# A change to a kernel

A Trainium2 kernel in raw Bass. Each change is traced through the code before it is run; then its result is given, and at the end why.

## The inputs

From the reference program:

~~~python
kernel_name = 'mk_adaln_d2_jaxref_r4_bd1af2'
~~~

The reference program's inputs, by name, type and shape:

~~~text
L0_attn_x: float32 [1, 4096, 256]
L0_attn_norm1_w: float32 [256]
L0_attn_Wq: float32 [256, 256]
L0_attn_Wk: float32 [256, 256]
L0_attn_Wv: float32 [256, 256]
L0_attn_beta_w: float32 [256, 1]
L0_attn_beta_b: float32 [1]
L0_attn_Wo: float32 [256, 256]
L0_attn_alpha_logit: float32 [256]
L0_attn_norm2_w: float32 [256]
L0_attn_w_gate: float32 [256, 512]
L0_attn_w_up: float32 [256, 512]
L0_attn_w_down: float32 [512, 256]
L0_ffn_router_W: float32 [2, 256, 6]
L0_ffn_router_b: float32 [2, 6]
L0_ffn_gate_bias: float32 [2, 6]
L0_ffn_exp_Wup: float32 [6, 256, 256]
L0_ffn_exp_bup: float32 [6, 256]
L0_ffn_exp_Wg: float32 [6, 256, 256]
L0_ffn_exp_bg: float32 [6, 256]
L0_ffn_exp_Wdown: float32 [6, 256, 256]
L0_ffn_exp_bdown: float32 [6, 256]
L0_ffn_share_Wup: float32 [256, 512]
L0_ffn_share_bup: float32 [512]
L0_ffn_share_Wg: float32 [256, 256]
L0_ffn_share_bg: float32 [256]
L0_ffn_share_Wdown: float32 [256, 256]
L0_ffn_share_bdown: float32 [256]
L0_ffn_norm_w: float32 [2, 256]
L0_c: float32 [1, 256]
L0_wmod: float32 [256, 1536]
L1_attn_beta: float32 [16]
L1_attn_Wq: float32 [256, 256]
L1_attn_bq: float32 [256]
L1_attn_Wk: float32 [256, 256]
L1_attn_bk: float32 [256]
L1_attn_Wv: float32 [256, 256]
L1_attn_bv: float32 [256]
L1_attn_Wo: float32 [256, 256]
L1_attn_bo: float32 [256]
L1_ffn_norm_weight: float32 [256]
L1_ffn_gate_w: float32 [8, 256]
L1_ffn_w1: float32 [8, 512, 256]
L1_ffn_b1: float32 [8, 512]
L1_ffn_w2: float32 [8, 256, 512]
L1_ffn_b2: float32 [8, 256]
L1_c: float32 [1, 256]
L1_wmod: float32 [256, 1536]
~~~

## The kernel

This version passes the check below. Parts that the changes do not touch are left out, as marked.

~~~python
import concourse.bass as bass
from concourse import mybir
from contextlib import ExitStack
F32, F32R, I32, BF16 = mybir.dt.float32, mybir.dt.float32r, mybir.dt.int32, mybir.dt.bfloat16
ALU, ACT = mybir.AluOpType, mybir.ActivationFunctionType
AX = mybir.AxisListType
P = 128
N, D = 4096, 256
KD = D // P
NT = N // P
TB = 512
NB = N // TB
CT = TB // P
HID = 2 * D
KH = HID // P
E0, NS, R0 = 6, 2, 2
U0 = NS + E0
# ... lines 18 to 38 left out
for _name, _w in (("norm_w", R0 * D), ("rb", R0 * E0), ("gb", R0 * E0), ("beta_b", 1)):
# ... lines 40 to 44 left out
NBB, NBD = blocks_of(E0), blocks_of(E1)
NQB, NQD = NBB * QB, NBD * QB
STEPS, LB, WM = 2 * NB + NBB, 2 + NBB, KD * D
# ... lines 48 to 63 left out
    def __init__(self, sem, per=1, credit=0):
        self.sem, self.per, self.credit = sem, per, credit
    def at(self, t, k=None):
        return t * self.per + (self.credit + (self.per if k is None else k))
# ... lines 68 to 71 left out
        self.sem, self.base, self.n = sem, 0, 0
    def loop(self, t, per):
        self.before, self.base, self.n, self.per = self.base + self.n, self.base + self.n + t * per, 0, per
# ... lines 75 to 88 left out
def three(pe, out, lhs, rhs, first=True, last=True):
    n, of = 0, 3 * len(lhs)
    for (lh, ll), (rh, rl) in zip(lhs, rhs):
        for a, b in ((lh, rh), (lh, rl), (ll, rh)):
            ins = pe.matmul(out, a, b, start=first and n == 0, stop=last and n == of - 1)
            n += 1
    return ins
# ... lines 96 to 127 left out
def modulation_vector(v, b, s, link, layer):
# ... lines 129 to 132 left out
    for j in (GA, GB):
# ... lines 134 to 139 left out
        last = v.scalar_tensor_tensor(b.mods[layer][:, j, :], b.gate_sign[layer][:, :], -1.0, b.mods[layer][:, j, :], ALU.add, ALU.mult)
# ... lines 141 to 166 left out
GATE_BANKS, UP_BANKS = (0, 7, 5, 6), (6, 4, 0, 7)
def a_tensor(pe, b, s):
    B = b.bank
# ... lines 170 to 180 left out
    def keys(t):
        pe.wait_ge(s.hT_hi.sem, s.hT_hi.at(t))
        pe.wait_ge(s.hT_lo.sem, s.hT_lo.at(t))
        for c in range(CT):
            three(pe, B[KEY_BANKS[c]][:, 0:WK], [h(k, c * P, P) for k in range(KD)], [W("wk", k, 0, WK) for k in range(KD)]).then_inc(s.k_ps.sem, 1)
    def values(t):
        for o in range(KD):
            three(pe, B[o][:, :], [W("wv", k, o * P, P) for k in range(KD)], [h(k) for k in range(KD)]).then_inc(s.v_ps.sem, 1)
    def queries(t):
        for o in range(KD):
            three(pe, B[4 + o][:, :], [W("wq", k, o * P, P) for k in range(KD)], [h(k) for k in range(KD)]).then_inc(s.q_ps.sem, 1)
# ... lines 192 to 221 left out
    def gate(t, o):
        three(pe, B[GATE_BANKS[o]][:, :], [W("w_gate", k, o * P, P) for k in range(KD)],
              [(b.h2T_hi[:, k, :], b.h2T_lo[:, k, :]) for k in range(KD)]).then_inc(s.gate_ps.sem, 1)
    def up(t, o):
        three(pe, B[UP_BANKS[o]][:, :], [W("w_up", k, o * P, P) for k in range(KD)],
              [(b.h2T_hi[:, k, :], b.h2T_lo[:, k, :]) for k in range(KD)]).then_inc(s.up_ps.sem, 1)
    def down(t, c):
# ... lines 229 to 231 left out
        ins = three(pe, B[4 + c // 2][:, (c % 2) * D:(c % 2 + 1) * D], [(b.mm_hi[:, k, chunk(c)], b.mm_lo[:, k, chunk(c)]) for k in range(KH)],
# ... lines 233 to 235 left out
    def early(t):
        pe.wait_ge(s.h2T_hi.sem, s.h2T_hi.at(t))
        pe.wait_ge(s.h2T_lo.sem, s.h2T_lo.at(t))
        gate(t, 0)
        up(t, 0)
    def between(t, l, second):
        if l <= 3:
            if second:
                if l == 2:
                    pe.wait_ge(s.sg.sem, s.sg.at(t, 1))
                if l == 3:
                    pe.wait_ge(s.sg.sem, s.sg.at(t, 2))
                up(t, l)
            else:
                if l == 3:
                    pe.wait_ge(s.mm_lo.sem, s.mm_lo.at(t, 1))
                gate(t, l)
        elif 2 * l - 9 + second in range(CT):
            down(t, 2 * l - 9 + second)
    def block(t, more, behind, last):
# ... lines 256 to 313 left out
        for c in range(CT):
            ins = three(pe, B[4 + c // 2][:, (c % 2) * D:(c % 2 + 1) * D], [(b.oT_hi[:, k, chunk(c)], b.oT_lo[:, k, chunk(c)]) for k in range(KD)],
# ... lines 316 to 344 left out
def a_scalar(act, b, s):
    B = b.bank
# ... lines 347 to 375 left out
    def silu(t, o):
        act.wait_ge(s.gate_ps.sem, s.gate_ps.at(t, o + 1))
        act.activation(b.sg[:, o, :], B[GATE_BANKS[o]][:, :], ACT.Silu).then_inc(s.sg.sem, 1)
# ... lines 379 to 381 left out
    def block(t, more, behind, last):
# ... lines 383 to 406 left out
        if more:
            keys(t + 1, b.sg)
# ... lines 409 to 444 left out
def a_vector(v, b, s, link):
    B = b.bank
# ... lines 447 to 488 left out
    def product(t, o):
        v.wait_ge(s.sg.sem, s.sg.at(t, o + 1))
        v.wait_ge(s.up_ps.sem, s.up_ps.at(t, o + 1))
        up = B[UP_BANKS[o]][:, :]
        v.tensor_tensor(up, up, b.sg[:, o, :], ALU.mult).then_inc(s.mm.sem, 1)
# ... lines 494 to 500 left out
    def block(t, more, behind, last):
# ... lines 502 to 534 left out
        for c in range(CT):
            v.wait_ge(s.dm_ps.sem, s.dm_ps.at(t, c + 1))
            v.wait_ge(s.m.sem, s.m.at(t, c))
            old, new = b.m[c % 2], b.m[1 - c % 2]
            v.tensor_tensor(new.rearrange("p k n -> p (k n)"), old.rearrange("p k n -> p (k n)"), B[7][:, :], ALU.add).then_inc(s.m.sem, 1)
# ... lines 540 to 642 left out
def routing_vector(v, b, s, link, kind):
    E = E1 if kind == "D" else E0
    g = b.logits[:, :, 0:E]
# ... lines 646 to 648 left out
    if kind == "D":
        v.tensor_copy(z, g).then_inc(link.sem, 1)
        v.wait_ge(link.sem, link.next())
    else:
        row = ROW["gb"] + (kind == "B1") * E0
        v.tensor_tensor(z, g, mid(b.rows[:, row:row + E0], NT), ALU.add).then_inc(link.sem, 1)
        v.wait_ge(link.sem, link.next())
    for pick, gate in ((one, ga), (two, gb)):
# ... lines 657 to 675 left out
        v.tensor_reduce(gate, t, AX.X, ALU.add).then_inc(link.sem, 1)
        v.wait_ge(link.sem, link.next())
    v.tensor_tensor(top, ga, gb, ALU.max).then_inc(link.sem, 1)
    v.wait_ge(link.sem, link.next())
    v.tensor_tensor(ga, ga, top, ALU.subtract).then_inc(link.sem, 1)
    v.wait_ge(link.sem, link.next())
    v.tensor_tensor(gb, gb, top, ALU.subtract).then_inc(s.gates[kind].sem, 1)
    v.wait_ge(s.gate_exp[kind].sem, s.gate_exp[kind].at(0))
    v.tensor_tensor(top, ga, gb, ALU.add).then_inc(link.sem, 1)
    v.wait_ge(link.sem, link.next())
    v.reciprocal(top, top).then_inc(link.sem, 1)
    v.wait_ge(link.sem, link.next())
    v.tensor_tensor(ga, ga, top, ALU.mult).then_inc(link.sem, 1)
    v.wait_ge(link.sem, link.next())
    v.tensor_tensor(gb, gb, top, ALU.mult).then_inc(link.sem, 1)
    v.wait_ge(link.sem, link.next())
def routing_scalar(act, b, s, kind):
    act.wait_ge(s.gates[kind].sem, s.gates[kind].at(0))
    act.activation(b.r_ga[:, :], b.r_ga[:, :], ACT.Exp).then_inc(s.gate_exp[kind].sem, 1)
    act.activation(b.r_gb[:, :], b.r_gb[:, :], ACT.Exp).then_inc(s.gate_exp[kind].sem, 1)
class Step:
    def __init__(self, i, kind, n, load, fresh, before):
        self.i, self.kind, self.n, self.load, self.fresh, self.before = i, kind, n, load, fresh, before
        self.dense = kind != "sort"
        self.par, self.unit, self.k = i % 2, {"new": 0, "old": 1}.get(kind), n % NBB
class Round:
    def __init__(self, rnd):
        self.rnd, self.first, self.count = rnd, rnd * STEPS, STEPS
        order = [("new", t) for t in range(NB)] + [("old", t) for t in range(NB)] + [("sort", k) for k in range(NBB)]
        self.steps, users = [], {}
        for j, (kind, n) in enumerate(order):
            load = {"new": 0, "old": 1}.get(kind, 2 + n)
            i = self.first + j
            self.steps.append(Step(i, kind, rnd * (NBB if kind == "sort" else NB) + n, rnd * LB + load, load not in users, users.get(load - 2)))
            users[load] = i
    def at(self, j):
        return self.steps[j] if 0 <= j < self.count else None
def turn_steps(rnd):
    turn = Round(rnd)
    for j in range(-1, turn.count):
        yield j, turn.at(j), turn.at(j + 1), turn.at(j + 2)
def tile_of(b, t, c=None):
    t = t % NB
    return b.x[:, t * CT * D:(t + 1) * CT * D] if c is None else b.x[:, (t * CT + c) * D:(t * CT + c + 1) * D]
def rows_of(dram, t):
    return dram[t * TB:(t + 1) * TB, :].rearrange("(c p) n -> p c n", p=P)
def by_chunk(tile):
    return tile.rearrange("p (c n) -> p c n", c=CT)
def b_bias(b, st, which, o):
    if st.dense:
        return b.bias_cols[:, st.unit, which * KD + o:which * KD + o + 1]
    return b.w_cols[st.n % 3][:, which * KD + o:which * KD + o + 1]
def b_sync(sp, b, s, r, d, dram, rnd):
    q0, t0, expert = rnd * LB, rnd * NB, {0: slice(0, 1), 1: slice(1, 2)}
# ... lines 730 to 736 stand in the diff
        if q < 2:
            sp.wait_ge(r.folded.sem, r.folded.at(q))
            sp.dma_start(b.w_raw[q][:, WM:2 * WM], b.up_turned[:, q, :]).then_inc(r.loaded[q % 2].sem, 16)
        else:
            sp.dma_start(b.w_raw[q % 2][:, WM:2 * WM], dram.folded[expert[n], :, :].squeeze(0)).then_inc(r.loaded[q % 2].sem, 16)
    def last_mat(n):
        q = q0 + n
        if q >= 2:
            sp.wait_ge(r.wd_lo.sem, r.wd_lo.at(q - 2))
        sp.dma_start(b.w_raw[q % 2][:, 2 * WM:3 * WM], d["units0"][expert[n], :, WM:2 * WM].squeeze(0)).then_inc(r.loaded_d[q % 2].sem, 16)
    def biases(n):
        kg = rnd * NBB + n - 2
        if kg >= 3:
            sp.wait_ge(r.o.sem, r.o.at(first_sort(kg - 3)))
        sp.dma_start(b.w_cols[kg % 3][:, :], dram.bias_cols[expert[n], :, :].squeeze(0)).then_inc(r.biased[kg % 3].sem, 16)
        sp.dma_start(b.w_b2[kg % 3][:, :], d["bdown0"][expert[n], :, :].squeeze(0)).then_inc(r.biased[kg % 3].sem, 16)
    for n in range(2):
        first_mats(n)
        last_mat(n)
    if rnd == 0:
        sp.wait_ge(r.folded.sem, r.folded.at(U0 - 1))
        sp.dma_start(dram.folded.rearrange("e p n -> p e n"), b.up_turned[:, :, :]).then_inc(r.fold_kept.sem, 16)
        sp.wait_ge(r.bias_folded.sem, r.bias_folded.at(0))
        sp.dma_start(dram.bias_cols.rearrange("e p n -> p e n"), b.bias_cols[:, :, :]).then_inc(r.fold_kept.sem, 16)
    if rnd == 1:
        for par in range(2):
            sp.wait_ge(r.scattered[par].sem, r.scattered[par].at((NBB - 1 - par) // 2))
        fetch_sync(sp, b, r, dram.kept[0], 0)
        fetch_sync(sp, b, r, dram.kept[0], 1)
    for t in range(NB):
        sp.wait_ge(r.h.sem, r.h.at(t0 + t))
        if t >= 2:
            sp.wait_ge(r.row_kept[t % 2].sem, r.row_kept[t % 2].at((t0 + t) // 2 - 1))
        sp.dma_start(rows_of(dram.rows[rnd], t), by_chunk(tile_of(b, t))).then_inc(r.row_kept[t % 2].sem, 16)
        if rnd == 1 and t + 2 < NB:
            fetch_sync(sp, b, r, dram.kept[0], t + 2)
    for par in range(2):
        sp.wait_ge(r.row_kept[par].sem, r.row_kept[par].at(rnd * (NB // 2) + NB // 2 - 1))
    if rnd == 0:
        sp.wait_ge(r.fold_kept.sem, r.fold_kept.at(0))
    for t in range(NB):
        if t >= 4:
            sp.wait_ge(r.gT_ps.sem, r.gT_ps.at(rnd * STEPS + NB + t - 4))
        elif rnd == 1:
            sp.wait_ge(r.ss.sem, r.ss.at(NB - 1))
        sp.dma_start(b.got[:, t % 4, :, :], rows_of(dram.rows[rnd], t)).then_inc(r.reloaded[t % 4].sem, 16)
    sp.wait_ge(r.expert.sem, r.expert.at(rnd))
    for n in range(2, LB + 1):
        if n < LB:
            first_mats(n)
        if n >= 3:
            last_mat(n - 1)
            biases(n - 1)
def first_sort(kg):
    return (kg // NBB) * STEPS + 2 * NB + kg % NBB
# ... lines 792 to 801 left out
    sp.dma_start(b.gate_raw[:, 1:, :], d["gate0"][1:].rearrange("e p n -> p e n")).then_inc(r.fold_in[1].sem, 16)
def fold_tensor(pe, b, r):
    B = b.bank
    gate = lambda u: b.gate_raw[:, max(u - NS + 1, 0), :]
    for u in range(U0):
        if u in (0, NS):
            pe.wait_ge(r.fold_in[u // NS].sem, r.fold_in[u // NS].at(0))
        if u >= len(FOLD_BANKS):
            pe.wait_ge(r.folded.sem, r.folded.at(u - len(FOLD_BANKS)))
        for o in range(KD):
            for k in range(KD):
                ins = pe.matmul(B[FOLD_BANKS[u % len(FOLD_BANKS)]][:, o * D:(o + 1) * D], b.up_turned[:, u, k * D + o * P:k * D + (o + 1) * P],
                                gate(u)[:, k * D:(k + 1) * D], start=k == 0, stop=k == KD - 1)
        ins.then_inc(r.fold_ps.sem, 1)
    pe.wait_ge(r.folded.sem, r.folded.at(FOLD_BANKS.index(FOLD_BIAS_BANK)))
    for u in range(U0):
        for o in range(KD):
            for k in range(KD):
                col = COL["bup"] + u * KD + k
                ins = pe.matmul(B[FOLD_BIAS_BANK][:, u * KD + o:u * KD + o + 1], gate(u)[:, k * D + o * P:k * D + (o + 1) * P], b.cols[:, col:col + 1], start=k == 0, stop=k == KD - 1)
    ins.then_inc(r.fold_ps.sem, 1)
    pe.wait_ge(r.folded.sem, r.folded.at(U0 - 1))
    pe.wait_ge(r.bias_folded.sem, r.bias_folded.at(0))
def fold_scalar(act, b, r):
    for u in range(U0):
        act.wait_ge(r.fold_ps.sem, r.fold_ps.at(u))
        act.activation(b.up_turned[:, u, :], b.bank[FOLD_BANKS[u % len(FOLD_BANKS)]][:, :], ACT.Copy).then_inc(r.folded.sem, 1)
def fold_vector(v, b, r):
    by_unit = lambda name: b.cols[:, COL[name]:COL[name] + U0 * KD].rearrange("p (e k) -> p e k", e=U0)
    v.wait_ge(r.fold_ps.sem, r.fold_ps.at(U0))
    v.tensor_copy(b.bias_cols[:, :, 0:KD], by_unit("bup"))
    v.tensor_tensor(b.bias_cols[:, :, KD:2 * KD], b.bank[FOLD_BIAS_BANK][:, 0:U0 * KD].rearrange("p (e k) -> p e k", e=U0), by_unit("bg"), ALU.add).then_inc(r.bias_folded.sem, 1)
def b_tensor(pe, b, s, r, rnd):
    B = b.bank
    part = lambda st, mat, k, c0, w: tuple(x[st.load % 2][:, mat * KD + k, c0:c0 + w] for x in (b.w_hi, b.w_lo))
    def turn(st):
        if st.kind == "new":
            pe.wait_ge(r.h.sem, r.h.at(st.n))
            src = lambda c, f: tile_of(b, st.n, c)[:, f * P:(f + 1) * P]
        elif st.kind == "old":
            t = st.n % NB
            pe.wait_ge(r.reloaded[t % 4].sem, r.reloaded[t % 4].at(rnd * 2 + t // 4))
            src = lambda c, f: b.got[:, t % 4, c, f * P:(f + 1) * P]
        else:
            pe.wait_ge(r.gathered[st.n % 4].sem, r.gathered[st.n % 4].at(st.n // 4))
            src = lambda c, f: b.got[:, st.n % 4, c, f * P:(f + 1) * P]
        if st.i > rnd * STEPS:
            pe.wait_ge(r.gT_lo.sem, r.gT_lo.at(st.i - 1))
            if st.kind == "new":
                pe.wait_ge(r.hT.sem, r.hT.at(st.n - 1))
        for f in range(KD):
            for c in range(QB):
                ins = pe.transpose(B[6 + f][:, c * P:(c + 1) * P], src(c, f), b.ident)
            ins.then_inc(r.gT_ps.sem, 1)
# ... lines 856 to 885 stand in the diff
            pe.wait_ge(r.wd_lo.sem, r.wd_lo.at(st.load))
        if st.i > rnd * STEPS:
            pe.wait_ge(r.o.sem, r.o.at(st.i - 1))
        for c in range(CT):
            out = B[4 + c // 2][:, (c % 2) * D:(c % 2 + 1) * D]
            ins = three(pe, out, [(b.m_hi[st.par][:, k, c * P:(c + 1) * P], b.m_lo[st.par][:, k, c * P:(c + 1) * P]) for k in range(KD)],
                        [part(st, 2, k, 0, D) for k in range(KD)], last=not st.dense)
            if st.dense:
                ins = pe.matmul(out, b.ones_r[:, :], b.bias_all[:, :], start=False, stop=True)
            if c % 2:
                ins.then_inc(r.down_ps.sem, 1)
    def counts():
        pe.wait_ge(r.picked.sem, r.picked.at(rnd))
        flat_picked = b.picked.rearrange("p e t -> p (e t)")
        pe.matmul(B[6][:, 0:E0 * NT], b.before, flat_picked, start=True, stop=True)
        pe.matmul(B[6][:, E0 * NT:2 * E0 * NT], b.every, flat_picked, start=True, stop=True).then_inc(r.counted.sem, 1)
    def inverse(j):
        pe.wait_ge(r.hot_in.sem, r.hot_in.at(4 * rnd + j))
        pe.wait_ge(r.hot_turn.sem, r.hot_turn.at(4 * rnd + j))
        pe.wait_ge(r.hot_part.sem, r.hot_part.at(4 * rnd + j))
        for col in range(COLS // 4):
            ins = pe.matmul(B[6][:, 0:2 * NQB], b.hot_in[:, col, :], b.hot_id[:, col, :, :].rearrange("p a q -> p (a q)"), start=col == 0, stop=col == COLS // 4 - 1)
        ins.then_inc(r.inverse.sem, 1)
    for j, now, after, third in turn_steps(rnd):
        if now is None:
# ... lines 911 to 917 stand in the diff
            if INVERT_AT < j <= INVERT_AT + 4:
# ... lines 919 to 925 stand in the diff
            logits(third)
        if j == COUNT_AT:
            pe.wait_ge(r.gT_lo.sem, r.gT_lo.at(third.i))
            counts()
        if INVERT_AT <= j < INVERT_AT + 4:
            pe.wait_ge(r.gT_lo.sem, r.gT_lo.at(third.i))
            inverse(j - INVERT_AT)
def b_scalar(act, b, s, r, rnd):
    B = b.bank
    def rounded(sig, done, st, lo, hi):
        loaded = r.loaded_d if lo == 2 * WM else r.loaded
        act.wait_ge(loaded[st.load % 2].sem, loaded[st.load % 2].at(st.load // 2))
        if st.before is not None:
            act.wait_ge(done.sem, done.at(st.before))
        elif st.load >= 2:
            act.wait_ge(done.sem, done.at(rnd * STEPS - 1))
        act.activation(b.w_hi_flat[st.load % 2][:, lo:hi], b.w_raw[st.load % 2][:, lo:hi], ACT.Copy).then_inc(sig.sem, 1)
    def up_weights(st):
        rounded(r.wu_hi, r.up_ps, st, 0, WM)
    def gate_weights(st):
        rounded(r.wg_hi, r.gate_ps, st, WM, 2 * WM)
    def down_weights(st):
        rounded(r.wd_hi, r.down_ps, st, 2 * WM, 3 * WM)
    def taken(st):
# ... lines 950 to 956 stand in the diff
                    act.wait_ge(r.logit_ps.sem, r.logit_ps.at(st.n - 1))
                act.activation(b.p_hT[:, f, :], B[6 + f][:, :], ACT.Copy).then_inc(r.hT.sem, 1)
    def gated(st):
        for o in range(KD):
            act.wait_ge(r.gate_ps.sem, r.gate_ps.at(st.i, o + 1))
            if o == 0 and not st.dense:
                act.wait_ge(r.biased[st.n % 3].sem, r.biased[st.n % 3].at(st.n // 3))
# ... lines 964 to 969 stand in the diff
                act.wait_ge(r.down_ps.sem, r.down_ps.at(st.i - 2))
            act.activation(b.m_hi[st.par][:, o, :], b.gs[:, o, :], ACT.Copy).then_inc(r.m_hi.sem, 1)
    def hot_part(j):
        act.wait_ge(r.hot_at.sem, r.hot_at.at(4 * rnd + j))
        act.activation(b.hot_id[:, :, 1, :], b.hot_at[:, :, :], ACT.Copy, scale=b.disp[:, DISP["p1"]]).then_inc(r.hot_part.sem, 1)
    if rnd == 1:
        weigh_scalar(act, b, r, 0, 0)
        weigh_scalar(act, b, r, 0, 1)
        square_scalar(act, b, r, 0, 0)
        weigh_scalar(act, b, r, 0, 2)
# ... lines 980 to 996 stand in the diff
            square_scalar(act, b, r, 0, j + 3)
            if j + 4 < NB:
                weigh_scalar(act, b, r, 0, j + 4)
        if j == ROUTE_AT:
            routing_scalar(act, b, s, ("B0", "B1")[rnd])
        if INVERT_AT <= j < INVERT_AT + 4:
            hot_part(j - INVERT_AT)
def back_of(b, group, t):
    return b.close_back[t % CLOSE_BUFS] if group else b.back[t % 2]
def weigh_scalar(act, b, r, group, t):
    back = back_of(b, group, t)
    if group == 0:
        act.wait_ge(r.fetched[t % 2].sem, r.fetched[t % 2].at(t // 2))
    else:
        act.wait_ge(r.closing[t].sem, r.closing[t].at(0))
    for c in range(CT):
        act.activation(back[:, 0, c, :], back[:, 0, c, :], ACT.Copy, scale=b.r_ga[:, t * CT + c:t * CT + c + 1]).then_inc(r.weighed.sem, 1)
def square_scalar(act, b, r, group, t):
    f = group * NB + t
    act.wait_ge(r.added.sem, r.added.at(f))
    if f >= 2:
        act.wait_ge(r.rs.sem, r.rs.at(NB + f - 2))
    for c in range(CT):
        act.activation(back_of(b, group, t)[:, 1, c, :], tile_of(b, t, c), ACT.Square, accum_out=b.p_ss[t % 2][:, c:c + 1]).then_inc(r.ss.sem, 1)
def mix_vector(v, b, r, group, t):
    f, back = group * NB + t, back_of(b, group, t)
    for c in range(CT):
        v.wait_ge(r.weighed.sem, r.weighed.at(f, c + 1))
        v.scalar_tensor_tensor(back[:, 0, c, :], back[:, 1, c, :], b.r_gb[:, t * CT + c:t * CT + c + 1], back[:, 0, c, :], ALU.mult, ALU.add).then_inc(r.mixed.sem, 1)
    v.wait_ge(r.mixed.sem, r.mixed.at(f))
    v.tensor_tensor(tile_of(b, t), tile_of(b, t), flat(back[:, 0, :, :]), ALU.add).then_inc(r.added.sem, 1)
def rms_gpsimd(g, b, r, group, t):
    f, par = group * NB + t, t % 2
    g.wait_ge(r.ss.sem, r.ss.at(f))
    absorb(g, b, par)
    g.tensor_scalar(b.p_rs[par][:, :], b.p_ss[par][:, :], 1.0 / D, RMS_EPS, ALU.mult, ALU.add).then_inc(r.var.sem, 1)
    g.wait_ge(r.var.sem, r.var.at(NB + f))
    g.tensor_tensor(b.p_rs[par][:, :], b.p_rs[par][:, :], b.neg_half[:, 0:CT], ALU.pow).then_inc(r.rs.sem, 1)
def b_vector(v, b, s, link, r, rnd):
    B = b.bank
    f32 = lambda ap: ap.bitcast(F32)
    def stats(t):
        par = t % 2
        for c in range(CT):
            v.bn_stats(b.p_stats[par][:, c, :], tile_of(b, t, c)).then_inc(r.stats.sem, 1)
        v.wait_ge(r.stats.sem, r.stats.at(t))
        absorb(v, b, par)
        for c in range(CT):
            v.bn_aggr(b.p_mv[par][:, c, :], b.p_stats[par][:, c, :]).then_inc(r.mv.sem, 1)
    def modulate(t):
        par = t % 2
        v.wait_ge(r.rs.sem, r.rs.at(t))
        v.wait_ge(r.x_kept[par].sem, r.x_kept[par].at(t // 2))
        for c in range(CT):
            x = tile_of(b, t, c)
            v.scalar_tensor_tensor(x, x, b.p_mv[par][:, c, 0:1], b.mods[0][:, CB, :], ALU.subtract, ALU.mult).then_inc(r.xn.sem, 1)
        for c in range(CT):
            x = tile_of(b, t, c)
            v.wait_ge(r.xn.sem, r.xn.at(t, c + 1))
            v.scalar_tensor_tensor(x, x, b.p_rs[par][:, c:c + 1], b.mods[0][:, SB, :], ALU.mult, ALU.add).then_inc(r.h.sem, 1)
    def normalise(t):
        v.wait_ge(r.rs.sem, r.rs.at(NB + t))
        for c in range(CT):
            x = tile_of(b, t, c)
            v.scalar_tensor_tensor(x, x, b.p_rs[t % 2][:, c:c + 1], b.rows[:, ROW["norm_w"]:ROW["norm_w"] + D], ALU.mult, ALU.mult).then_inc(r.h.sem, 1)
    def far(t):
        if t < NB:
            if rnd == 0:
                stats(t)
            else:
                mix_vector(v, b, r, 0, t)
    def near(t):
        if t < NB:
            if rnd == 0:
                modulate(t)
            else:
                normalise(t)
# ... lines 1074 to 1080 stand in the diff
        v.tensor_tensor(b.w_lo_flat[st.load % 2][:, a:z], b.w_raw[st.load % 2][:, a:z], f32(b.w_hi_flat[st.load % 2][:, a:z]), ALU.subtract).then_inc(lo.sem, 1)
    def up_weights(st):
        low(r.wu_hi, r.wu_lo, st, 0, WM)
    def gate_weights(st):
        low(r.wg_hi, r.wg_lo, st, WM, 2 * WM)
    def down_weights(st):
        low(r.wd_hi, r.wd_lo, st, 2 * WM, 3 * WM)
    def taken(st):
        for f in range(KD):
            v.wait_ge(r.gT_hi.sem, r.gT_hi.at(st.i, f + 1))
            if st.kind == "new":
                v.wait_ge(r.hT.sem, r.hT.at(st.n, f + 1))
            v.tensor_tensor(b.gT_lo[st.par][:, f, :], B[6 + f][:, :], f32(b.gT_hi[st.par][:, f, :]), ALU.subtract).then_inc(r.gT_lo.sem, 1)
    def gated(st):
        for o in range(KD):
            v.wait_ge(r.sg.sem, r.sg.at(st.i, o + 1))
            v.scalar_tensor_tensor(b.gs[:, o, :], B[o][:, :], b_bias(b, st, 0, o), b.gs[:, o, :], ALU.add, ALU.mult).then_inc(r.m.sem, 1)
        for o in range(KD):
            v.wait_ge(r.m_hi.sem, r.m_hi.at(st.i, o + 1))
            v.tensor_tensor(b.m_lo[st.par][:, o, :], b.gs[:, o, :], f32(b.m_hi[st.par][:, o, :]), ALU.subtract).then_inc(r.m_lo.sem, 1)
    def send(st):
        if st.kind == "sort" and st.n >= 2:
            v.wait_ge(r.scattered[st.n % 2].sem, r.scattered[st.n % 2].at(st.n // 2 - 1))
        if st.kind == "new":
            v.wait_ge(r.row_kept[st.n % 2].sem, r.row_kept[st.n % 2].at(st.n // 2))
        for i in range(2):
            v.wait_ge(r.down_ps.sem, r.down_ps.at(st.i, i + 1))
            if st.dense:
                y = tile_of(b, st.n)[:, 2 * i * D:2 * (i + 1) * D]
                v.tensor_tensor(y, y, B[4 + i][:, :], ALU.add).then_inc(r.o.sem, 1)
            else:
                v.tensor_tensor(b.sent[st.n % 2][:, 2 * i:2 * i + 2, :], B[4 + i][:, :].rearrange("p (c n) -> p c n", c=2), mid(b.w_b2[st.n % 3], 2), ALU.add).then_inc(r.o.sem, 1)
    if rnd == 0:
        far(0)
        near(0)
        far(1)
        near(1)
        far(2)
    else:
        far(0)
        far(1)
        near(0)
        far(2)
# ... lines 1124 to 1141 stand in the diff
                down_weights(after)
        if now is not None:
            send(now)
        far(j + 4)
        near(j + 3)
        if j == ROUTE_AT:
            routing_vector(v, b, s, link, ("B0", "B1")[rnd])
            picked_vector(v, b, link, r, rnd)
        if j == COUNT_AT:
            ranks_vector(v, b, link, r, rnd)
            places_vector(v, b, link, r)
            hot_vector(v, b, r, rnd, 0)
        if INVERT_AT <= j < INVERT_AT + 4:
            inverted_vector(v, b, link, r, rnd, j - INVERT_AT)
            if j < INVERT_AT + 3:
                hot_vector(v, b, r, rnd, j - INVERT_AT + 1)
        if j == INVERT_AT + 3:
            index_vector(v, b, link, r)
def picked_vector(v, b, link, r, rnd):
    one, two = b.r_one[:, :, 0:E0], b.r_two[:, :, 0:E0]
    v.tensor_tensor(b.picked.rearrange("p e t -> p t e"), one, two, ALU.add).then_inc(r.picked.sem, 1)
def ranks_vector(v, b, link, r, rnd):
    E, nblk = E0, NBB
    table = lambda name: b.disp[:, DISP[name]]
    by_expert = lambda ap: ap.rearrange("p (e t) -> p e t", e=E)
    earlier, tile = b.bank[6][:, 0:E * NT], b.bank[6][:, E * NT:2 * E * NT]
    v.wait_ge(r.counted.sem, r.counted.at(rnd))
    v.tensor_tensor_scan(b.upto, table("reset")[:, 0:E * NT], tile, 0.0, ALU.mult, ALU.add).then_inc(link.sem, 1)
    v.wait_ge(link.sem, link.next())
    v.tensor_tensor(b.rank_of, b.upto, tile, ALU.subtract).then_inc(link.sem, 1)
    v.tensor_tensor(b.over, by_expert(b.upto)[:, :, NT - 1:NT].broadcast_to([P, E, N // BS]), mid(table("thr"), E), ALU.is_gt).then_inc(link.sem, 1)
    v.wait_ge(link.sem, link.next())
    v.tensor_tensor(b.rank_of, b.rank_of, earlier, ALU.add).then_inc(r.ranked.sem, 1)
    v.wait_ge(link.sem, link.next())
    v.tensor_reduce(b.n_blocks, b.over, AX.X, ALU.add).then_inc(link.sem, 1)
    v.wait_ge(link.sem, link.next())
    v.tensor_tensor_scan(b.last_block, b.ones[:, 0:E], b.n_blocks, 0.0, ALU.mult, ALU.add).then_inc(link.sem, 1)
    v.wait_ge(link.sem, link.next())
    v.tensor_tensor(b.first_block, b.last_block, b.n_blocks, ALU.subtract).then_inc(link.sem, 1)
    v.tensor_tensor(b.past, spread(table("blk")[:, 0:nblk], E), mid(b.last_block, nblk), ALU.is_ge).then_inc(link.sem, 1)
    v.wait_ge(link.sem, link.next())
    v.wait_ge(r.ranked.sem, r.ranked.at(rnd))
    v.scalar_tensor_tensor(by_expert(b.rank_of), spread(b.first_block, NT), float(BS), by_expert(b.rank_of), ALU.mult, ALU.add).then_inc(link.sem, 1)
    v.wait_ge(link.sem, link.next())
    v.tensor_reduce(b.expert_f, b.past, AX.X, ALU.add).then_inc(link.sem, 1)
    v.wait_ge(link.sem, link.next())
    v.wait_ge(link.sem, link.next())
    v.tensor_scalar(b.expert_i, b.expert_f, float(E - 1), float(NS), ALU.min, ALU.add).then_inc(r.expert.sem, 1)
def places_vector(v, b, link, r):
    E = E0
    one, two = b.r_one[:, :, 0:E0], b.r_two[:, :, 0:E0]
    by_expert = lambda ap: ap.rearrange("p (e t) -> p e t", e=E)
    for i, pick in enumerate((one, two)):
        v.tensor_tensor(b.where, pick.rearrange("p t e -> p e t"), by_expert(b.rank_of), ALU.mult).then_inc(link.sem, 1)
# ... lines 1196 to 1232 left out
def b_gpsimd(g, b, s, r, dram, rnd):
    def rs(t):
        par = t % 2
# ... lines 1236 to 1244 left out
    def gathers(k):
# ... lines 1246 to 1248 left out
        else:
            g.wait_ge(r.gT_ps.sem, r.gT_ps.at(rnd * STEPS + 2 * NB - 1))
# ... lines 1251 to 1291 left out
    for par in range(2):
# ... lines 1293 to 1311 left out
    B = b.bank
# ... lines 1313 to 1368 left out
        par = t % 2
# ... lines 1370 to 1399 left out
    B = b.bank
# ... lines 1401 to 1418 left out
        par = t % 2
# ... lines 1420 to 1427 left out
        par = t % 2
# ... lines 1429 to 1482 left out
    B = b.bank
# ... lines 1484 to 1564 left out
def d_prep_vector(v, b, s, r):
    def stats(t):
        par = t % 2
# ... lines 1568 to 1574 left out
        par = t % 2
# ... lines 1576 to 1586 left out
        par = t % 2
# ... lines 1588 to 1594 left out
    def logits(t):
        v.wait_ge(r.logit_ps.sem, r.logit_ps.at(t))
        v.tensor_copy(b.logits[:, t * CT:(t + 1) * CT, 0:E1], b.bank[4 + t % 2][:, 0:CT * E1].rearrange("p (c e) -> p c e", c=CT)).then_inc(r.logits.sem, 1)
    stats(0)
    for t in range(NB):
# ... lines 1600 to 1604 left out
        if t >= 2:
            logits(t - 2)
    normalise(NB - 1)
    logits(NB - 2)
    logits(NB - 1)
def d_prep_gpsimd(g, b, r):
    def rs(t):
        par = t % 2
# ... lines 1613 to 1618 left out
        par = t % 2
# ... lines 1620 to 1638 left out
def d_prep_scalar(act, b, r):
    def squares(t):
        par = t % 2
# ... lines 1642 to 1644 left out
    def take(t):
        par = t % 2
        for k in range(KD):
            act.wait_ge(r.hT_ps.sem, r.hT_ps.at(t, k + 1))
            act.activation(b.p_hT[par][:, k, :], b.bank[2 * par + k][:, :], ACT.Copy).then_inc(r.hT.sem, 1)
# ... lines 1650 to 1654 left out
def d_prep_tensor(pe, b, r):
    for t in range(NB):
        par = t % 2
        pe.wait_ge(r.hn.sem, r.hn.at(t))
        if t >= 2:
            pe.wait_ge(r.logits.sem, r.logits.at(t - 2))
# ... lines 1661 to 1665 left out
        for c in range(CT):
            for k in range(KD):
                ins = pe.matmul(b.bank[4 + par][:, c * E1:(c + 1) * E1], b.p_hT[par][:, k, c * P:(c + 1) * P], b.router["D"][:, k, :],
# ... lines 1669 to 1680 left out
    earlier, tile = b.bank[0][:, 0:E * NT], b.bank[1][:, 0:E * NT]
# ... lines 1682 to 1718 left out
    for par in range(2):
# ... lines 1720 to 1762 left out
        par = k % 3
# ... lines 1764 to 1775 left out
    for par in range(2):
# ... lines 1777 to 1787 left out
        par = k % 4
# ... lines 1789 to 1796 left out
    for par in range(2):
# ... lines 1798 to 1806 left out
def d_tensor(pe, b, r):
    B = b.bank
    w1 = lambda par, k, o: tuple(x[par][:, k * HID + o * P:k * HID + (o + 1) * P] for x in (b.w1_hi, b.w1_lo))
    w2 = lambda par, k: tuple(x[par][:, k * D:(k + 1) * D] for x in (b.w2_hi, b.w2_lo))
    def turn(k):
        par = k % 2
        pe.wait_ge(r.gathered[k % 4].sem, r.gathered[k % 4].at(k // 4))
        if k >= 1:
            pe.wait_ge(r.gT_lo.sem, r.gT_lo.at(k - 1))
# ... lines 1816 to 1819 left out
    def up(k):
        par = k % 2
        pe.wait_ge(r.gT_lo.sem, r.gT_lo.at(k))
        pe.wait_ge(r.w1_lo.sem, r.w1_lo.at(k))
        for o in range(KH):
            if k >= 1:
                pe.wait_ge(r.m_lo.sem, r.m_lo.at(k - 1, o + 1))
            three(pe, B[o][:, :], [w1(par, f, o) for f in range(KD)], [(b.gT_hi[par][:, f, :], b.gT_lo[par][:, f, :]) for f in range(KD)]).then_inc(r.up_ps.sem, 1)
    def down(k):
        par = k % 2
# ... lines 1830 to 1833 left out
        for c in range(QB):
            ins = three(pe, B[4 + c // 2][:, (c % 2) * D:(c % 2 + 1) * D],
# ... lines 1836 to 1840 left out
    up(0)
    for k in range(NBD):
        if k + 1 < NBD:
            up(k + 1)
# ... lines 1845 to 1847 left out
def d_scalar(act, b, r):
    B = b.bank
    def taken(k):
        for f in range(KD):
            act.wait_ge(r.gT_ps.sem, r.gT_ps.at(k, f + 1))
            act.activation(b.gT_hi[k % 2][:, f, :], B[6 + f][:, :], ACT.Copy).then_inc(r.gT_hi.sem, 1)
    def first(k):
        act.wait_ge(r.loaded[k % 3].sem, r.loaded[k % 3].at(k // 3))
        if k >= 2:
            act.wait_ge(r.up_ps.sem, r.up_ps.at(k - 2))
# ... lines 1858 to 1863 left out
    def hidden(k):
        def gelu(o):
            act.wait_ge(r.up_ps.sem, r.up_ps.at(k, o + 1))
# ... lines 1867 to 1878 left out
    taken(0)
    first(1)
    taken(1)
    hidden(0)
    second(0)
    for k in range(NBD):
# ... lines 1885 to 1888 left out
        if k + 2 < NBD:
            taken(k + 2)
        if k + 1 < NBD:
            second(k + 1)
def d_vector(v, b, r):
    B = b.bank
    f32 = lambda ap: ap.bitcast(F32)
    def taken(k):
        for f in range(KD):
            v.wait_ge(r.gT_hi.sem, r.gT_hi.at(k, f + 1))
            v.tensor_tensor(b.gT_lo[k % 2][:, f, :], B[6 + f][:, :], f32(b.gT_hi[k % 2][:, f, :]), ALU.subtract).then_inc(r.gT_lo.sem, 1)
# ... lines 1900 to 1916 left out
    taken(0)
    first(1)
    taken(1)
    hidden(0)
    second(0)
    for k in range(NBD):
# ... lines 1923 to 1926 left out
        if k + 2 < NBD:
            taken(k + 2)
# ... lines 1929 to 1936 left out
def d_combine_vector(v, b, r):
    for t in range(NB):
# ... lines 1939 to 1942 left out
        for c in range(CT):
            v.wait_ge(r.gated.sem, r.gated.at(t, c + 1))
            xt = b.x[:, (t * CT + c) * D:(t * CT + c + 1) * D]
            v.tensor_tensor(xt, xt, back[:, 0, c, :], ALU.add).then_inc(r.summed.sem, 1)
def d_combine_gpsimd(g, b, r):
    for t in range(NB):
        for c in range(CT):
            g.wait_ge(r.mixed.sem, r.mixed.at(t, c + 1))
            g.tensor_tensor(b.back[t % 4][:, 0, c, :], b.back[t % 4][:, 0, c, :], b.mod[:, GB, :], ALU.mult).then_inc(r.gated.sem, 1)
def program(nc, d, out):
    ctx = ExitStack()
    with ctx:
# ... lines 1955 to 1962 left out
        b.bank = [ctx.enter_context(nc.psum_tensor(f"bank{i}", [P, TB], F32)) for i in range(8)]
# ... lines 1964 to 1975 left out
        with ExitStack() as a:
# ... lines 1977 to 2002 left out
            with ExitStack() as late:
                b.h2T_hi = sb(late, "a_h2T_hi", [P, KD, TB], F32R)
                b.h2T_lo = sb(late, "a_h2T_lo", [P, KD, TB], F32R)
                b.sg = sb(late, "a_sg", [P, KH, TB])
                b.mm_hi = sb(late, "a_mm_hi", [P, KH, TB], F32R)
                b.mm_lo = sb(late, "a_mm_lo", [P, KH, TB], F32R)
        s_table = signals("", dict(load_small=80, load_x0=16, load_x=16, a_scaled=1, a_hi_done=1, set=1, alpha_e=1, h1_kept=1, stored=16, a_w=len(A_MATS), stats=CT, mv=CT, rs1=1, xn=CT, h1=CT, ss1=CT,
# ... lines 2010 to 2013 left out
                               h2T_ps=KD, h2T_hi=KD, h2T_lo=KD, gate_ps=KH, up_ps=KH, sg=KH, mm=KH, mm_hi=KH, mm_lo=KH, down_ps=2, y=(2, 1),
# ... lines 2015 to 2027 left out
        b.router = {kind: sb(after_a, "router_" + kind, [P, KD, E1 if kind == "D" else E0]) for kind in ("B0", "B1", "D")}
        b.disp = sb(after_a, "disp", [P, NDISP])
        b.before, b.every = sb(after_a, "before", [P, P], BF16), sb(after_a, "every", [P, P], BF16)
        b.logits, b.r_z, b.r_t, b.r_one, b.r_two = (sb(after_a, n, [P, NT, EP]) for n in ("logits", "r_z", "r_t", "r_one", "r_two"))
# ... lines 2032 to 2051 left out
        with ExitStack() as sc:
# ... lines 2053 to 2059 left out
            b.gT_hi, b.gT_lo = ([sb(sc, f"{n}{i}", [P, KD, BS], F32R) for i in range(2)] for n in ("gT_hi", "gT_lo"))
            b.p_hT = sb(sc, "p_hT", [P, KD, TB])
# ... lines 2062 to 2065 left out
            dispatch_buffers(sc, "b", E0, NBB)
# ... lines 2067 to 2087 left out
        with ExitStack() as sc:
# ... lines 2089 to 2093 left out
            with ExitStack() as e:
                b.p_h, b.p_xn, b.p_gh, b.p_sq = ([sb(e, f"pd_{n}{i}", [P, CT, D]) for i in range(2)] for n in ("h", "xn", "gh", "sq"))
                b.p_hT = [sb(e, f"pd_hT{i}", [P, KD, TB]) for i in range(2)]
            with ExitStack() as e:
                b.gT_hi, b.gT_lo = ([sb(e, f"d_{n}{i}", [P, KD, BS], F32R) for i in range(2)] for n in ("gT_hi", "gT_lo"))
# ... lines 2099 to 2103 left out
        a_names = ("stats", "mv", "h1", "hT_ps", "k_ps", "rk", "ema", "vtok_ps", "vtok", "kT_ps", "kT", "g_ps", "pt_ps", "aT_ps", "aT", "aTm0", "aTm", "x", "xT",
                   "ax_ps", "ax", "xax_ps", "xaxT_ps", "tT", "wT_ps", "wT", "u_ps", "u", "oT_ps", "oT_hi", "ss2", "rs3", "hn2", "h2T_ps", "h2T_hi", "h2T_lo", "gate_ps",
                   "up_ps", "sg", "mm", "mm_hi", "mm_lo", "down_ps")
        b_table = dict(stats=(CT, NB), mv=(CT, NB), var=(1, 3 * NB), rs=(1, 3 * NB), xn=(CT, 2 * NB), h=(CT, 2 * NB), gT_ps=(KD, 2 * STEPS), gT_hi=(KD, 2 * STEPS),
                       gT_lo=(KD, 2 * STEPS), hT=(KD, 2 * NB), logit_ps=(1, 2 * NB), logits=(1, 2 * NB), wu_hi=(1, 2 * LB), wu_lo=(1, 2 * LB), wg_hi=(1, 2 * LB),
                       wg_lo=(1, 2 * LB), wd_hi=(1, 2 * LB), wd_lo=(1, 2 * LB), up_ps=(KD, 2 * STEPS), folded=(1, U0), bias_folded=(1, 1), gate_ps=(KD, 2 * STEPS),
                       sg=(KD, 2 * STEPS), m=(KD, 2 * STEPS), m_hi=(KD, 2 * STEPS), m_lo=(KD, 2 * STEPS), down_ps=(2, 2 * STEPS), o=(2, 2 * STEPS),
# ... lines 2111 to 2139 left out
        s.gates = {k: signal("gates_" + k) for k in ("B0", "B1", "D")}
        s.gate_exp = {k: signal("gate_exp_" + k, 2) for k in ("B0", "B1", "D")}
        last = NB - 1
        vector_chain, gpsimd_chain = (ctx.enter_context(nc.semaphore(n)) for n in ("vector_chain", "gpsimd_chain"))
        internal = lambda name, n: nc.dram_tensor(name, (n, D), F32, kind="Internal").ap()
        dram = Names(x=internal("b_x", N), folded=nc.dram_tensor("b_folded", (U0, P, WM), F32, kind="Internal").ap(), bias_cols=nc.dram_tensor("b_bias_cols", (U0, P, 2 * KD), F32, kind="Internal").ap(),
                     rows=[internal(f"b_rows{i}", N) for i in range(R0)], kept=[internal(f"b_kept{i}", SLOT_TOP + NBB * BS) for i in range(R0)])
        def sync_b(sp):
# ... lines 2148 to 2155 left out
            for i, kind in enumerate(("B0", "B1")):
                sp.dma_start(b.router[kind][:, :, :], d["router"][i].rearrange("(k p) e -> p k e", p=P)).then_inc(s.load_b.sem, 16)
            sp.dma_start(b.router["D"][:, :, :], d["gate_w"].rearrange("(k p) e -> p k e", p=P)).then_inc(s.load_b.sem, 16)
# ... lines 2159 to 2180 left out
            v.tensor_copy(b.before, b.disp[:, DISP["before"]]).then_inc(link.sem, 1)
# ... lines 2182 to 2201 left out
        d_table = dict(stats=("stats", CT), mv=("mv", CT), var=("var", 1), rs=("rs", 1), xn=("xn", CT), h=("h", CT), ss=("ss", CT), var2=("wu_hi", 1),
                       rs2=("wu_lo", 1), hn=("weighed", CT), gh=("mixed", CT), xh=("added", CT), hT_ps=("hT", KD), hT=("folded", KD), logit_ps=("logit_ps", 1), logits=("logits", 1),
                       picked=("picked", 1), counted=("counted", 1), expert=("expert", 1), hot_at=("hot_at", 1), hot_in=("hot_in", 1), hot_turn=("hot_turn", 1),
                       hot_part=("hot_part", 1), inverse=("inverse", 1), gather_at=("gather_at", 1), scatter_at=("scatter_at", 1), gT_ps=("gT_ps", KD), gT_hi=("gT_hi", KD),
                       gT_lo=("gT_lo", KD), w1_hi=("wg_hi", 1), w1_lo=("wg_lo", 1), w2_hi=("wd_hi", 1), w2_lo=("wd_lo", 1), up_ps=("up_ps", KH), m=("m", KH), m_hi=("m_hi", KH),
                       m_lo=("m_lo", KH), down_ps=("down_ps", 2), o=("o", 2), weighed=("bias_folded", CT), mixed=("gate_ps", CT), gated=("sg", CT), summed=("x", CT))
# ... lines 2208 to 2232 left out
        def vector_d(v, link):
            v.wait_ge(rc.x.sem, rc.x.at(last))
            d_prep_vector(v, bD, s, rd)
            v.wait_ge(rd.logits.sem, rd.logits.at(last))
# ... lines 2237 to 2335 left out
def laid_out(i):
# ... lines 2337 to 2356 left out
    w["router"], w["gate_w"] = f("router_W"), i["L1_ffn_gate_w"].T
# ... lines 2358 to 2372 left out
def kernel(**inputs):
# ... lines 2374 to 2378 left out
    d = {k[3:]: nc.dram_tensor(k, v.shape, mybir.dt.from_np(v.dtype), kind="ExternalInput").ap() for k, v in arrays.items()}
    out = nc.dram_tensor("out_x", (N, D), F32, kind="ExternalOutput").ap()
# ... lines 2381 to 2383 left out
~~~

## The check

Each version is built for the chip and then run in the instruction-level simulator with its race detector on. The run must end, and the outputs must be finite and agree with the reference within bounds. A version can fail by a data race, a semaphore race, a deadlock, NaN or inf, wrong values, a read of memory that it has not written, or a refusal by the build. The simulator fills memory that was never written with NaN and refuses most reads of bytes that still belong to an earlier tile. The race detector takes semaphore waits and drains, with what follows from them, as order. Queue order serves between TensorE's matmuls and transposes, except in the row-tile case below; on another engine it does not order a compute instruction's write after an earlier compute instruction's read, whatever the distance. It also counts as data races, when nothing orders them, two engines on one PSUM bank and 32-partition quadrant, reads included; two matmuls from different row tiles of one tiling mode into one bank and quadrant; and two Pool instructions in which different Q7 cores both read or both write the same 16 partitions, the cores being counted from each operand's start partition. A wait on an engine's compute instruction covers its earlier compute instructions. Most reads of SBUF or PSUM bytes last written under another tensor's name are refused, padding included.

## Change 1, to the kernel above

~~~diff
--- before.py
+++ after.py
@@ -730,7 +730,7 @@
     def first_mats(n):
         q = q0 + n
         if q >= 2:
-            sp.wait_ge(r.wg_lo.sem, r.wg_lo.at(q - 2))
+            sp.wait_ge(r.wu_lo.sem, r.wu_lo.at(q - 2))
         if n >= 2:
             expert[n] = bass.ds(sp.value_load(b.expert_i[0:1, n - 2:n - 1], min_val=NS, max_val=U0 - 1), 1)
         sp.dma_start(b.w_raw[q % 2][:, 0:WM], d["units0"][expert[n], :, 0:WM].squeeze(0)).then_inc(r.loaded[q % 2].sem, 16)
@@ -856,30 +856,30 @@
     def logits(st):
         pe.wait_ge(r.hT.sem, r.hT.at(st.n))
         if st.i > rnd * STEPS:
-            pe.wait_ge(r.sg.sem, r.sg.at(st.i - 1))
+            pe.wait_ge(r.m.sem, r.m.at(st.i - 1, 1))
         for c in range(CT):
             for k in range(KD):
-                ins = pe.matmul(B[2][:, c * E0:(c + 1) * E0], b.p_hT[:, k, c * P:(c + 1) * P], b.router[("B0", "B1")[rnd]][:, k, :], start=k == 0, stop=k == KD - 1)
+                ins = pe.matmul(B[0][:, c * E0:(c + 1) * E0], b.p_hT[:, k, c * P:(c + 1) * P], b.router[("B0", "B1")[rnd]][:, k, :], start=k == 0, stop=k == KD - 1)
         ins.then_inc(r.logit_ps.sem, 1)
-    def up(st):
+    def gate(st):
         pe.wait_ge(r.gT_lo.sem, r.gT_lo.at(st.i))
         if st.fresh:
+            pe.wait_ge(r.wg_lo.sem, r.wg_lo.at(st.load))
+        if st.i > rnd * STEPS:
+            pe.wait_ge(r.sg.sem, r.sg.at(st.i - 1))
+        for o in range(KD):
+            three(pe, B[2 + o][:, :], [part(st, 1, k, o * P, P) for k in range(KD)],
+                  [(b.gT_hi[st.par][:, k, :], b.gT_lo[st.par][:, k, :]) for k in range(KD)]).then_inc(r.gate_ps.sem, 1)
+    def up(st):
+        if st.fresh:
             pe.wait_ge(r.wu_lo.sem, r.wu_lo.at(st.load))
+        if st.kind == "new":
+            pe.wait_ge(r.logits.sem, r.logits.at(st.n))
         for o in range(KD):
             if st.i > rnd * STEPS:
                 pe.wait_ge(r.m.sem, r.m.at(st.i - 1, o + 1))
             three(pe, B[o][:, :], [part(st, 0, k, o * P, P) for k in range(KD)],
                   [(b.gT_hi[st.par][:, k, :], b.gT_lo[st.par][:, k, :]) for k in range(KD)]).then_inc(r.up_ps.sem, 1)
-    def gate(st):
-        if st.fresh:
-            pe.wait_ge(r.wg_lo.sem, r.wg_lo.at(st.load))
-        if st.kind == "new":
-            pe.wait_ge(r.logits.sem, r.logits.at(st.n))
-        if st.i > rnd * STEPS:
-            pe.wait_ge(r.sg.sem, r.sg.at(st.i - 1))
-        for o in range(KD):
-            three(pe, B[2 + o][:, :], [part(st, 1, k, o * P, P) for k in range(KD)],
-                  [(b.gT_hi[st.par][:, k, :], b.gT_lo[st.par][:, k, :]) for k in range(KD)]).then_inc(r.gate_ps.sem, 1)
     def down(st):
         pe.wait_ge(r.m_lo.sem, r.m_lo.at(st.i))
         if st.fresh:
@@ -911,7 +911,7 @@
             turn(after)
             logits(after)
         if after is not None:
-            up(after)
+            gate(after)
         if third is not None:
             if j == COUNT_AT + 1:
                 pe.wait_ge(r.ranked.sem, r.ranked.at(rnd))
@@ -919,7 +919,7 @@
                 pe.wait_ge(r.inverted.sem, r.inverted.at(4 * rnd + j - INVERT_AT - 1))
             turn(third)
         if after is not None:
-            gate(after)
+            up(after)
         if now is not None:
             down(now)
         if third is not None and third.kind == "new":
@@ -950,7 +950,7 @@
         for f in range(KD):
             act.wait_ge(r.gT_ps.sem, r.gT_ps.at(st.i, f + 1))
             if f == 0 and st.i - 2 >= rnd * STEPS:
-                act.wait_ge(r.gate_ps.sem, r.gate_ps.at(st.i - 2))
+                act.wait_ge(r.up_ps.sem, r.up_ps.at(st.i - 2))
             act.activation(b.gT_hi[st.par][:, f, :], B[6 + f][:, :], ACT.Copy).then_inc(r.gT_hi.sem, 1)
             if st.kind == "new":
                 if st.n >= 1:
@@ -964,6 +964,7 @@
             if st.i > rnd * STEPS:
                 act.wait_ge(r.m_lo.sem, r.m_lo.at(st.i - 1, o + 1))
             act.activation(b.gs[:, o, :], B[2 + o][:, :], ACT.Silu, bias=b_bias(b, st, 1, o)).then_inc(r.sg.sem, 1)
+    def rounded_product(st):
         for o in range(KD):
             act.wait_ge(r.m.sem, r.m.at(st.i, o + 1))
             if o == 0 and st.i - 2 >= rnd * STEPS:
@@ -980,17 +981,19 @@
         square_scalar(act, b, r, 0, 1)
     for j, now, after, third in turn_steps(rnd):
         if now is None:
+            gate_weights(after)
+            taken(after)
             up_weights(after)
-            taken(after)
-            gate_weights(after)
+        if third is not None and third.fresh:
+            gate_weights(third)
+        if after is not None:
+            gated(after)
         if third is not None:
+            taken(third)
             if third.fresh:
                 up_weights(third)
-            taken(third)
-            if third.fresh:
-                gate_weights(third)
         if after is not None:
-            gated(after)
+            rounded_product(after)
             if after.fresh:
                 down_weights(after)
         if rnd == 1 and j + 3 < NB:
@@ -1074,7 +1077,7 @@
     def logits(st):
         v.wait_ge(r.logit_ps.sem, r.logit_ps.at(st.n))
         t, row = st.n % NB, ROW["rb"] + rnd * E0
-        v.tensor_tensor(b.logits[:, t * CT:(t + 1) * CT, 0:E0], B[2][:, 0:CT * E0].rearrange("p (c e) -> p c e", c=CT),
+        v.tensor_tensor(b.logits[:, t * CT:(t + 1) * CT, 0:E0], B[0][:, 0:CT * E0].rearrange("p (c e) -> p c e", c=CT),
                         mid(b.rows[:, row:row + E0], CT), ALU.add).then_inc(r.logits.sem, 1)
     def low(hi, lo, st, a, z):
         v.wait_ge(hi.sem, hi.at(st.load))
@@ -1124,18 +1127,18 @@
         near(1)
     for j, now, after, third in turn_steps(rnd):
         if now is None:
+            gate_weights(after)
+            taken(after)
             up_weights(after)
-            taken(after)
-            gate_weights(after)
             logits(after)
         elif after is not None and after.kind == "new":
             logits(after)
         if third is not None:
             if third.fresh:
-                up_weights(third)
+                gate_weights(third)
             taken(third)
             if third.fresh:
-                gate_weights(third)
+                up_weights(third)
         if after is not None:
             gated(after)
             if after.fresh:
~~~

### Trace

1. The diff, in order.
 - `first_mats`: the wait before refilling `w_raw[q % 2]` moves from `wg_lo` to `wu_lo`.
 - PE `logits`: bank 2 becomes bank 0; its wait becomes `m.at(st.i - 1, 1)`.
 - PE `gate`: takes over the `gT_lo` wait, keeps `wg_lo` and `sg`, writes banks 2 and 3.
 - PE `up`: loses `gT_lo`, gains the `logits` wait, writes banks 0 and 1.
 - PE loop: `gate(after)`, `turn(third)`, `up(after)`, where it was up, turn, gate.
 - ScalarE `taken`: `gate_ps.at(i - 2)` becomes `up_ps.at(i - 2)`, guarding `gT_hi[par]`.
 - ScalarE `gated`: split into `gated` (Silu into `gs`) and `rounded_product` (`m_hi`).
 - ScalarE loop: gate weights, gated, taken, up weights, rounded product.
 - VectorE `logits`: reads bank 0.
 - VectorE loop: gate and up weights swapped around `taken`.

2. `first_mats`. Both DMAs, into `[0:WM]` and `[WM:2 * WM]`, follow the wait `wu_lo.at(q - 2)`. For q = 2 this is load 0. VectorE issues the subtraction that signals `wg_lo` for load 0 before the one that signals `wu_lo` (j = -1: gate_weights, taken, up_weights). The check lets a wait on an engine's compute instruction cover earlier compute ones, so both VectorE reads of `w_raw[0]` are done. The ScalarE reads are done too, since `low` waits on `wg_hi` and on `wu_hi`. For load 1, VectorE at j = 6 (third = step 8, fresh) has the same order. This closes.

3. Weight copies. At j = 14, third is step 16, load 2, with `before` = users[0] = step 7. `gate_weights` waits `gate_ps.at(7)` and `up_weights` waits `up_ps.at(7)`, each the last reader of its own region of `w_hi` and `w_lo`. At j = 15, third is step 17, load 3, before = 15, and gate(15) was issued at j = 14. At j = 16, third is step 18, load 4, before = 16, issued at j = 15. Each region still waits on the matmuls that read it; no wait points forward.

4. `gT_hi`/`gT_lo` reuse. For third = step 2 (j = 0), ScalarE waits `up_ps.at(0)`. PE issues gate(0) before up(0), and MATMULs complete in program order as the Trainium skill's TensorE page says, so both readers of `gT[0]` are done. VectorE writes `gT_lo` after `gT_hi.at(2, f + 1)`, which follows that wait. `up` has no `gT_lo` wait of its own, but `gate` of the same step waits for it earlier on the same PE queue. This closes.

5. Bank 0 shared by logits and up. At j = -1: logits(0) writes bank 0, VectorE `logits(after)` reads it and signals, and up(0) waits `logits.at(0)`. At the end of j = -1, third is step 1: PE logits(1) waits `m.at(0, 1)`, VectorE's first product of step 0, which is its read of bank 0. VectorE reads logits(1) at the start of j = 0, and up(1) waits for it. The logits side of bank 0 is guarded in both directions, provided that VectorE's product read really follows up(0).

6. Is the product read ordered after the up matmuls? VectorE `gated`, which the diff does not alter, is:
 `v.wait_ge(r.sg.sem, r.sg.at(st.i, o + 1))`
 `v.scalar_tensor_tensor(b.gs[:, o, :], B[o][:, :], b_bias(b, st, 0, o), b.gs[:, o, :], ALU.add, ALU.mult)`.
 The operand `B[o]` is the output of `up`. No `up_ps` wait stands there. `sg` comes from ScalarE `gated`, which waits `gate_ps.at(st.i, o + 1)`. Before the change PE issued up(after) ahead of gate(after), so `gate_ps` covered `up`. After it, PE issues gate(after), turn(third), up(after). `gate_ps` of the step now says nothing about its `up`.

7. Does another wait supply `up_ps` of the same step? By hand at j = -1, after = 0, third = 1. VectorE runs gate_weights(0), taken(0), up_weights(0), logits(0). Third is not fresh (load 0 is already in users). `taken(1)` waits `gT_hi.at(1, f + 1)`, and for a new step `hT.at(1, f + 1)`. ScalarE produces those from `gT_ps.at(1, f + 1)`; PE's turn(1) lies after gate(0) but before up(0). The ScalarE wait `up_ps.at(st.i - 2)` is skipped because 1 - 2 < 0, and the logits wait is `logit_ps.at(0)`, before gate(0). Then `gated(0)` waits `sg.at(0, 1)`, from `gate_ps.at(0, 1)`. The chain reaches turn(1) at most, never up(0).

8. A middle trip, j = 3: after = 4, third = 5. `taken(5)` on ScalarE waits `up_ps.at(3)`, one step too early. `sg.at(4, 1)` reaches gate(4). A sort trip, j = 16: after = 17, third = 18. VectorE also runs `up_weights(18)`, whose `wu_hi` waited `up_ps.at(16)`; again one step early. At j = 22 with STEPS > 24 the pattern is the same, and in the last trips, with third None, even `taken` is absent. In no trip does VectorE wait for up(after) before its product.

9. Does the reverse side order it? up(after) waits `m.at(st.i - 1, o + 1)` and, if new, `logits.at(st.n)`. For step 0 the first is skipped and the second refers to VectorE's logits read, ahead of the product. Nothing makes up(0) precede or follow the product read of step 0. So PE's write of bank 0 (all 128 partitions) and VectorE's read of the same bytes are unordered. The same holds for bank 1. The PSUM page of the Trainium skill says that a TensorE write and a VectorE read on one bank and quadrant at once raise a collision, and asks for a semaphore guard by bank.

10. The guard on logits falls with it. logits(1) waits `m.at(0, 1)`, satisfied by the unordered product. It comes later than up(0) on the PE queue, so that pair of writes remains in order; only the product read is loose.

11. ScalarE split. `rounded_product(after)` waits `m.at(st.i, o + 1)`, signalled by VectorE `gated(after)`. VectorE before that needs `gT_hi` of third and, if fresh, `wu_hi` of third, both issued by ScalarE ahead of `rounded_product`. `gated(after)` on ScalarE waits `m_lo.at(st.i - 1, o + 1)`, from VectorE's previous trip. No cycle.

12. PE queue for deadlock. gate(after) needs `gT_lo(after)` and `wg_lo` from the preceding trip; turn(third) needs `gT_lo(after)`; up(after) needs `m(now)` and `logits(after)`; down(now) needs `m_lo(now)`. VectorE meets each without waiting on a later PE item. `first_mats` waits `wu_lo(q - 2)`, signalled long before. No hang.

13. Weighing. Buffer reuse, weight staging and the logits bank close. The fault is the missing order between `up` and VectorE's product, present from step 0 on every schedule as an absent happens-before edge. Stale bank contents could also give wrong values, but the race detector should meet the unordered pair on bank 0 first. The forecast is a data race between PE's `up` matmul and VectorE's `scalar_tensor_tensor` read of `B[o]`.

Verdict before the run: it fails with a data race (chance of passing: 3 in 100).

### Result

The version failed with a data race.

~~~text
PsumBankConflict: PSUM bank conflict (core 0): DVE READ(bank0) and the earlier PE WRITE(bank0) both use PSUM bank 0, partitions 0-31, and nothing orders them: the earlier instruction is PE instruction #2838 and engine DVE is only synchronized with PE instructions through #2832.
Prior Instruction I-14140 :  PE Matmult out=[dt.float32@bank0_set:[[512, 128], [1, 512]]] in=[dt.float32r@gT_hi0_set+512:[[1024, 128], [1, 512]], dt.float32r@w_lo0_set+256:[[1536, 128], [1, 128]]] start_tensor_calc=False stop_tensor_calc=True tile_size=(128, 128) tile_position=(0, 0)  update:S[xT]++1
Current Instruction I-9136 : DVE TensorScalarPtr wait:S[xaxT_ps]>=49 out=[dt.float32@gs_set:[[1024, 128], [1, 512]]] in=[dt.float32@bank0_set:[[512, 128], [1, 512]], dt.float32@bias_cols_set:[[32, 128], [1, 1]], dt.float32@gs_set:[[1024, 128], [1, 512]]] op0=AluOpType.add reverse0=False op1=AluOpType.mult reverse1=False apply_transpose=False is_tensor_scalar_addr=False is_scalar_tensor_tensor=True is_tensor_tensor_scan=False negate_second_output=False  update:S[tT]++1
~~~

## Trying a fix

Steps 6 to 9 found it. PE #2838 is `up`'s last matmul for o = 0: `w_lo0_set+256` is matrix 0, k = 1. DVE's `TensorScalarPtr` reads bank0 ordered only through #2832. VectorE's `gated` must wait for the same step's `up_ps`.

~~~diff
--- before.py
+++ after.py
@@ -1098,4 +1098,5 @@
         for o in range(KD):
             v.wait_ge(r.sg.sem, r.sg.at(st.i, o + 1))
+            v.wait_ge(r.up_ps.sem, r.up_ps.at(st.i, o + 1))
             v.scalar_tensor_tensor(b.gs[:, o, :], B[o][:, :], b_bias(b, st, 0, o), b.gs[:, o, :], ALU.add, ALU.mult).then_inc(r.m.sem, 1)
         for o in range(KD):
~~~

Each product now follows the six matmuls that fill its bank, and `m` again guards later writes to that bank. The wait closes no cycle: `up(after)` needs `m` of the preceding step, and `logits(after)` and weights that VectorE signals earlier. The `sg` wait stays for bank 2 + o and `gs`. Left-out round boundaries or a semaphore reused under another name could still hide a second fault, but the printed waits cover the reordered readers. Chance of passing: 88 in 100.

The patched version passed the check.

The pass confirms that the missing wait was the fault and that nothing else in change 1 fails the check; the patched version was not run on a chip. The patch cures the fault: each product now waits for its own `up` group. It keeps the new gate, turn, up order and gives up only the premature read. Two phrases of the try need correcting. VectorE's `sg` wait serves `gs`, not bank 2 + o, since its product does not read that bank; PE's own `sg` wait in `gate` guards that bank. And `m` does not guard later writes "again": in the failed version too it was signalled after the product's read, so later writes that waited for it were already ordered after that read. The forecast's doubt about left-out round boundaries did not come true.

## Why change 1 failed

The rule that decides the case is in the check and in the PSUM page of the Trainium skill: two engines on one bank and quadrant need an order between them. Before the change, `up(after)` stood ahead of `gate(after)` on PE, and a wait on an engine's compute instruction covers its earlier compute instructions, so `sg`, through `gate_ps`, covered `up`. By that page a real overlap raises `PSUM_COLLISION` and can return wrong data (not run).

The trace in hindsight. The forecast before the run was right. Steps 6 and 7 decided it.

Two supporting phrases in step 12 are false. "signalled long before": for q = 4, `first_mats` waits `wu_lo.at(2)`, which VectorE signals only in trip j = 14, two trips before load 4 is staged. "from the preceding trip": at j = -1, `gT_lo(0)` and `wg_lo(0)` are made in that same trip. No cycle follows from either, and the patched version passed. In step 10, "The guard on logits falls with it" is false as well: `logits(1)` waits for `m.at(0, 1)`, which is signalled after the product's read, and follows `up(0)` on the PE queue, so its write stays ordered after both. For the same reason the proviso at the end of step 5 is not needed for the logits writes. That pass also settles for the checker the reuse, staging, logits-bank and deadlock doubts of steps 2 to 5, 11 and 12.

To carry over. When two matmul groups on one PE queue are swapped, list every instruction on another engine that relied on the later group's semaphore to cover both groups, whether it reads a result bank or overwrites an operand, and check that each is still ordered, by its own wait or through a chain of waits, after every group it depends on.
